# A change to a kernel

A Trainium2 kernel in raw Bass. Each change is traced through the code before it is run; then its result is given, and at the end why.

## The inputs

From the reference program:

~~~python
kernel_name = 'mk_macaron_d1_jaxref_r4_3b79d4'
_drawn_inputs = setup_inputs
def setup_inputs(seed: int=0):
    np.random.seed(seed)
    _w = jnp.asarray
    def _L0_attn_setup():
        import jax, jax.numpy as jnp
        import numpy as np
        from jax import lax
        B, T, HID, NH = (4, 512, 256, 16)
        D = HID // NH
        LN_EPS = 1e-05
        NORM_EPS = 1e-06
        key = jax.random.key(seed)
        ks = jax.random.split(key, 3)
        s = 0.02
        return {'x': jax.random.normal(ks[0], (B, T, HID), jnp.float32), 'ln_g': jnp.ones((HID,), jnp.float32), 'ln_b': jnp.zeros((HID,), jnp.float32), 'w_qkvb': jax.random.normal(ks[1], (HID, 4 * HID), jnp.float32) * s, 'b_qkvb': jnp.zeros((4 * HID,), jnp.float32), 'w_out': jax.random.normal(ks[2], (HID, HID), jnp.float32) * s, 'b_out': jnp.zeros((HID,), jnp.float32)}
    _L0_attn_in = _L0_attn_setup()
    def _L0_ffn_setup():
        import jax, jax.numpy as jnp
        import numpy as np
        D_IN, D_HID = (256, 1024)
        def _ternary(key, shape):
            return jax.random.randint(key, shape, -1, 2).astype(jnp.float32)
        def _tlin(x, w, s):
            return jnp.einsum('bsi,oi->bso', x, w) * s
        key = jax.random.key(seed)
        ks = jax.random.split(key, 12)
        inv = lambda fan: 1.0 / np.sqrt(fan).astype(np.float32)
        return {'x': jax.random.normal(ks[0], (4, 512, D_IN), dtype=jnp.float32), 'w1_w': _ternary(ks[1], (D_HID, D_IN)), 'w1_s': jax.random.uniform(ks[2], (D_HID,), dtype=jnp.float32) * inv(D_IN), 'w2_w': _ternary(ks[3], (D_HID, D_IN)), 'w2_s': jax.random.uniform(ks[4], (D_HID,), dtype=jnp.float32) * inv(D_IN), 'h1_w': _ternary(ks[5], (D_HID, D_HID)), 'h1_s': jax.random.uniform(ks[6], (D_HID,), dtype=jnp.float32) * inv(D_HID), 'h2_w': _ternary(ks[7], (D_HID, D_HID)), 'h2_s': jax.random.uniform(ks[8], (D_HID,), dtype=jnp.float32) * inv(D_HID), 'w3_w': _ternary(ks[9], (D_IN, D_HID)), 'w3_s': jax.random.uniform(ks[10], (D_IN,), dtype=jnp.float32) * inv(D_HID)}
    _L0_ffn_in = _L0_ffn_setup()
    _d = {'L0_attn_x': _L0_attn_in['x'], 'L0_attn_ln_g': _L0_attn_in['ln_g'], 'L0_attn_ln_b': _L0_attn_in['ln_b'], 'L0_attn_w_qkvb': _L0_attn_in['w_qkvb'], 'L0_attn_b_qkvb': _L0_attn_in['b_qkvb'], 'L0_attn_w_out': _L0_attn_in['w_out'], 'L0_attn_b_out': _L0_attn_in['b_out'], 'L0_ffn_w1_w': _L0_ffn_in['w1_w'], 'L0_ffn_w1_s': _L0_ffn_in['w1_s'], 'L0_ffn_w2_w': _L0_ffn_in['w2_w'], 'L0_ffn_w2_s': _L0_ffn_in['w2_s'], 'L0_ffn_h1_w': _L0_ffn_in['h1_w'], 'L0_ffn_h1_s': _L0_ffn_in['h1_s'], 'L0_ffn_h2_w': _L0_ffn_in['h2_w'], 'L0_ffn_h2_s': _L0_ffn_in['h2_s'], 'L0_ffn_w3_w': _L0_ffn_in['w3_w'], 'L0_ffn_w3_s': _L0_ffn_in['w3_s']}
    _x0 = _d['L0_attn_x']
    _d['L0_attn_x'] = jax.random.normal(jax.random.fold_in(jax.random.key(seed), 1), (4, 1024, 256), dtype=_x0.dtype)
    del _x0
    return _d
def setup_inputs(seed=0):
    import zlib
    import numpy as np
    out = dict(_drawn_inputs(seed))
    spreads = {'L0_attn_ln_g': (1.0, 0.2),
     'L0_attn_ln_b': (0.0, 0.1),
     'L0_attn_b_qkvb': (0.0, 0.1),
     'L0_attn_b_out': (0.0, 0.1)}
    factors = {}
    for name, (base, spread) in spreads.items():
        noise = np.random.default_rng([zlib.crc32(name.encode()), seed]).standard_normal(out[name].shape)
        drawn = base * np.exp(spread * noise) if base else spread * noise
        out[name] = jnp.asarray(drawn.astype(out[name].dtype))
    for name, factor in factors.items():
        out[name] = (out[name] * factor).astype(out[name].dtype)
    return out
~~~

## The kernel

This version passes the check below. Parts that the changes do not touch are left out, as marked.

~~~python
from contextlib import ExitStack
import concourse.bass as bass
from concourse import mybir
F32 = mybir.dt.float32
F16 = mybir.dt.float16
ALU = mybir.AluOpType
ACT = mybir.ActivationFunctionType
AX = mybir.AxisListType
P = 128
B, T, HID = 4, 1024, 256
NH, D = 16, 16
FF = 1024
LN_EPS = 1e-5
NORM_EPS = 1e-6
KT_IN = HID // P
KT_FF = FF // P
SLAB_T = 128
SLABS = T // SLAB_T
N = B * SLAB_T
C = 16
CH = SLAB_T // C
# ... lines 22 to 25 left out
ITEMS = GP * CH
RUNS = 2 * ITEMS
COLS = KT_IN * N
HALVES = 2
HCH = CH // HALVES
HRUNS = RUNS // HALVES
RING = 4
PAR = {}
for _name, _n in (("w1_s", KT_FF), ("w2_s", KT_FF), ("h1_s", KT_FF), ("h2_s", KT_FF), ("w3_s", KT_IN),
                  ("ln_g", KT_IN), ("ln_b", KT_IN), ("b_qkvb", 4 * KT_IN), ("b_out", KT_IN)):
    PAR[_name] = (sum(n for _, n in PAR.values()), _n)
NPAR = sum(n for _, n in PAR.values())
W_AT = {}
for _name, _n in (("w1", KT_IN * FF), ("w2", KT_IN * FF), ("h1", KT_FF * FF), ("h2", KT_FF * FF), ("w3", KT_FF * HID)):
    W_AT[_name] = (sum(n for _, n in W_AT.values()), _n)
W_COLS = sum(n for _, n in W_AT.values())
# ... lines 42 to 44 left out
W_DONE = {name: -(-(at + n) // W_PIECE) for name, (at, n) in W_AT.items()}
KK = [(t, t) for t in range(1, C)]
QK = [(t, t + 1) for t in range(C)]
KK_AT = [HRUNS * t * (t - 1) // 2 for t in range(C + 1)]
DOTS = HALVES * (len(KK) + len(QK))
DOT_KK = [h * len(KK) for h in range(HALVES)]
DOT_QK = [HALVES * len(KK) + h * len(QK) for h in range(HALVES)]
SPLITS = DOT_QK[1] - DOT_KK[1]
PAIR_BUFFERS, HALF_BUFFERS = 4, 3
L2, L3, LO = 2 * KT_FF, 2 * KT_FF + 4 * KT_FF, 2 * KT_FF + 8 * KT_FF
SLOTS = LO + KT_FF
FFN_BANKS = 4
FFN_S, FFN_V = 4 * KT_FF, KT_IN
FFN_U = FFN_S + FFN_V
# ... lines 59 to 66 left out
ATT_STEPS = STEP_KNORM + CH * CHUNK_STEPS + 1
TICKS = 2 * SLOTS
ACT_LAG, POOL_LAG = 2, 3
E_PROJ = [2, 3, 4, 5, 8, 9, 10, 11]
E_NORM, E_KROOT = 7, 10
# ... lines 72 to 98 stand in the diff
    return ATT_USES[:j + 1].count(who)
def dots_beside(c):
    if 1 <= c < HCH:
        return range(DOT_KK[1] + 5 * (c - 1), DOT_KK[1] + 5 * c)
    if c >= HCH:
        return range(DOT_QK[0] + 4 * (c - HCH), DOT_QK[0] + 4 * (c - HCH) + 4)
# ... lines 105 to 108 left out
DOT_TICK = {DOT_KK[0] + i: E_RETR[0] + 2 + 2 * i // 3 for i in range(len(KK))}
for _c in range(CH):
    DOT_TICK.update({q: E_RETR[_c] + 3 + 3 * i // 2 for i, q in enumerate(dots_beside(_c))})
DOT_TICK.update({DOT_QK[1] + i: E_STATE[-1] + 2 + i for i in range(len(QK))})
U_DOT, U_RETR = {}, {}
for _e in range(TICKS):
    for _c in range(CH):
        if _e == E_RETR[_c]:
            U_RETR[_c] = U_SCAN + len(U_DOT) + len(U_RETR)
    for _q in [q for q, e in DOT_TICK.items() if e == _e]:
        U_DOT[_q] = U_SCAN + len(U_DOT) + len(U_RETR)
U_OUT = U_SCAN + DOTS + CH
# ... lines 121 to 123 left out
def is_split(q):
    return DOT_KK[1] <= q < DOT_QK[1]
def dots_at(tick, split=None):
    return [q for q, e in DOT_TICK.items() if e == tick and split in (None, is_split(q))]
def dot(q):
    if q < DOT_QK[0]:
        h, j = divmod(q, len(KK))
        return (False, h) + KK[j]
    h, j = divmod(q - DOT_QK[0], len(QK))
    return (True, h) + QK[j]
def build(nc, x, w, wqkvb, wout, par, out):
    with ExitStack() as ctx:
# ... lines 136 to 154 left out
        X = sb("X", [P, RING, KT_IN, N])
        xc = sb("xc", [P, KT_IN, N])
        xn = sb("xn", [P, KT_IN, N])
        roots = sb("roots", [P, 2, N])
        feature_sum = roots[:, 1, :]
        xn_hi = sb("xn_hi", [P, KT_IN, N], F16)
        xn_lo = sb("xn_lo", [P, KT_IN, N], F16)
        gate = sb("gate", [P, 2, N])
# ... lines 163 to 190 left out
        x_loaded, par_loaded, att_w_loaded, w_staged, stored = (sem(n) for n in (
            "x_loaded", "par_loaded", "att_w_loaded", "w_staged", "stored"))
        masks_step, masks_ready, side_ready, consts_ready, u_zeroed, w_ready = (sem(n) for n in (
            "masks_step", "masks_ready", "side_ready", "consts_ready", "u_zeroed", "w_ready"))
        ln_summed, ln_filled, ln_read, ln_squared, ln_sq_summed, ln_inverted, ln_rooted, ln_normed = (sem(n) for n in (
            "ln_summed", "ln_filled", "ln_read", "ln_squared", "ln_sq_summed", "ln_inverted", "ln_rooted", "ln_normed"))
        ln_hi, ln_lo = sem("ln_hi"), sem("ln_lo")
        ffn_filled, ffn_read, ffn_added = sem("ffn_filled"), sem("ffn_read"), sem("ffn_added")
# ... lines 199 to 210 left out
        def weight(name, k, m):
            at, n = W_AT[name]
            width = HID if name == "w3" else FF
            a = at + k * width + m * P
            return w_sb[:, a:a + P]
        def slab(s):
            return X[:, bass.ds(s % RING, 1), :, :].rearrange("p s k n -> p (s k) n")
# ... lines 218 to 221 left out
        def at_chunk(ap, c):
            return ap.rearrange("p (g c b t) -> p g c b t", c=CH, b=2, t=C)[:, :, c, :, :]
# ... lines 224 to 231 left out
            return att_bank[U_RETR[c] % ATT_BANKS][:, 0:GB * 2 * C].rearrange("p (g w) -> p g w", w=2 * C)
        u_view = u_ps.rearrange("p (g n t) -> p g n t", n=4, t=C)[:, :, 0::3, :]
        def ffn_ps(off, j):
            return ffn_bank[(off + j) % FFN_BANKS][:, :]
        def pair(buf, q):
# ... lines 237 to 275 stand in the diff
        def by_itself(call, job, second, ln, ffn, lag=0):
            whole_norm(job, ln)
            for k in range(SLOTS):
                if second:
                    for part in [p for p, e in LN_SECOND.items() if e == k]:
                        ln(part, second)
                if k >= lag:
                    ffn(call, k - lag)
        @block.sync
        def _(sp):
            def load(s, slot):
                sp.dma_start(X[:, bass.ds(slot, 1), :, :], x[:, bass.ds(s, 1), :, :]).then_inc(x_loaded, 16)
            def store(s, slot):
                sp.dma_start(out[:, bass.ds(s, 1), :, :], X[:, bass.ds(slot, 1), :, :]).then_inc(stored, 16)
            def stage_piece(i):
                if i >= W_STAGES:
                    sp.wait_ge(w_ready, i - W_STAGES + 1)
                a = i % W_STAGES * W_PIECE
                sp.dma_start(stage[:, a:a + W_PIECE], w[:, i * W_PIECE:(i + 1) * W_PIECE]).then_inc(w_staged, 16)
                sp.wait_ge(w_staged, 16 * (i + 1))
            sp.dma_start(par_sb[:, :], par).then_inc(par_loaded, 16)
            load(0, 0)
            sp.wait_ge(x_loaded, 16)
            for i in range(W_PIECES):
                stage_piece(i)
                if i == 2:
                    load(1, 1)
            sp.dma_start(wqkvb_sb[:, :, :], wqkvb).then_inc(att_w_loaded, 16)
            sp.dma_start(wout_sb[:, :, :], wout).then_inc(att_w_loaded, 16)
# ... lines 305 to 319 stand in the diff
            pool.memset(average[:, :], 1.0 / HID).then_inc(masks_ready, 1)
            pool.memset(head_ones[:, :], 1.0).then_inc(masks_step, 1)
            pool.wait_ge(masks_step, 1)
            view = head_ones[:, :].rearrange("p (h i) -> p h i", i=D)
            pool.affine_select(out=view, in_=view, compare_op=ALU.is_ge, fill=0.0, base=0,
# ... lines 325 to 330 left out
            def ln(part, job):
                i, s, kind, n, _ = job
                if part == "sum":
                    if kind == "ffn1":
                        pool.wait_ge(x_loaded, s * 16 + 16)
# ... lines 336 to 349 stand in the diff
                if part == "low" and kind == "att":
# ... lines 351 to 357 stand in the diff
                pool.wait_ge(hid_hi_ready, n * UNITS + (u + 1))
                pool.tensor_tensor(hid_lo[layer % 2][:, m, :], hid[:, u % 3, :], hid_hi[layer % 2][:, m, :],
                                   ALU.subtract).then_inc(hid_lo_ready, 1)
            def ffn(call, k):
                n, _, _ = call
                if k < L2 and k % 2:
                    m = k // 2
                    pool.wait_ge(ffn_read, n * FFN_S + (2 * m + 2))
                    pool.tensor_tensor(hid[:, m % 3, :], hid[:, m % 3, :], gate[:, m % 2, :], ALU.mult).then_inc(hid_mixed, 1)
                    if m >= 1:
                        low(n, m - 1)
                elif k == L2:
                    low(n, KT_FF - 1)
                elif L2 <= k < LO and k % 8 == 7:
                    u = KT_FF + (k - L2) // 8 * 2
                    low(n, u)
                    low(n, u + 1)
            def make_pairs(s, q):
# ... lines 376 to 378 left out
                if q >= PAIR_BUFFERS:
                    if is_split(q - PAIR_BUFFERS):
                        pool.wait_ge(pairs_ready, s * DOTS + (q - PAIR_BUFFERS + 1))
# ... lines 382 to 390 left out
            def make_kz(s, c):
                if c >= 1:
                    pool.wait_ge(dstate_ready, s * CH + c)
                pool.wait_ge(k_turned, s * CH + (c + 1))
# ... lines 395 to 399 left out
            def attention(s, e):
                for q in dots_at(e + LOW_LEAD, True):
                    low_pairs(s, q)
                for split, lead in PAIR_LEAD.items():
                    for q in dots_at(e + lead, split):
                        make_pairs(s, q)
                for c in range(CH):
                    if e == E_RETR[c] + 6:
# ... lines 408 to 416 stand in the diff
            act.mul(w3_half[:, :], par_sb[:, PAR["w3_s"][0]:PAR["w3_s"][0] + KT_IN], 0.5).then_inc(consts_ready, 1)
            act.mul(ln_gain[:, :], par_sb[:, PAR["ln_g"][0]:PAR["ln_g"][0] + KT_IN],
                    (1.0 + LN_EPS) ** -0.5).then_inc(consts_ready, 1)
            act.wait_ge(consts_ready, 2)
            def ln(part, job):
# ... lines 422 to 429 stand in the diff
                    act.activation(r, r, ACT.Sqrt).then_inc(ln_rooted, 1)
                if part == "y_root" and kind == "att":
                    act.wait_ge(y_inverted, s * 1 + 1)
                    act.activation(roots[:, 0, :], roots[:, 0, :], ACT.Sqrt).then_inc(y_rooted, 1)
                if part == "apply":
                    act.wait_ge(ln_normed, i * 1 + 1)
                    if kind == "att":
                        for k in range(KT_IN):
                            act.activation(xn[:, k, :], xn[:, k, :], ACT.Identity, scale=ln_gain[:, k:k + 1],
                                           bias=p("ln_b", k)).then_inc(att_normed, 1)
                    else:
                        act.copy(xn_hi[:, :, :], xn[:, :, :]).then_inc(ln_hi, 1)
# ... lines 442 to 446 left out
            def ffn(call, k):
                n, off, _ = call
                if k < L2:
                    m = k // 2
                    act.wait_ge(ffn_filled, n * FFN_U + (k + 1))
                    if k % 2 == 0:
                        if m >= 2:
                            act.wait_ge(hid_mixed, n * KT_FF + (m - 1))
                        act.activation(gate[:, m % 2, :], ffn_ps(off, k), ACT.Silu, scale=p("w1_s", m)).then_inc(ffn_read, 1)
                    else:
                        if m >= 3:
                            act.wait_ge(hid_lo_ready, n * UNITS + (m - 2))
                        act.activation(hid[:, m % 3, :], ffn_ps(off, k), ACT.Copy, scale=p("w2_s", m)).then_inc(ffn_read, 1)
                        if m >= 1:
                            high(n, m - 1)
                elif k == L2:
                    high(n, KT_FF - 1)
                elif L2 <= k < LO and k % 8 == 7:
                    u = KT_FF + (k - L2) // 8 * 2
                    for i in range(2):
                        j = KT_FF + u + i
                        layer, m = divmod(u + i, KT_FF)
                        act.wait_ge(ffn_filled, n * FFN_U + (j + 1))
                        act.wait_ge(hid_lo_ready, n * UNITS + (u + i - 2))
                        act.activation(hid[:, (u + i) % 3, :], ffn_ps(off, j), ACT.Gelu,
                                       scale=p(("h1_s", "h2_s")[layer - 1], m)).then_inc(ffn_read, 1)
                    for i in range(2):
                        act.wait_ge(ffn_read, n * FFN_S + (KT_FF + u + i + 1))
                        high(n, u + i)
            def project(s, i):
                j, use = PROJ[i], U_PROJ[i]
                which, g = divmod(j, KT_IN)
                cols = slice(g * N, (g + 1) * N)
                ps = att_bank[use % ATT_BANKS][:, :]
                dest = (KQ[:, 1, cols], k_raw[:, cols], V[:, cols], beta[:, cols])[which]
                act.wait_ge(att_filled, s * ATT_U + (use + 1))
                if which == 1:
                    act.activation(k_sq[:, cols], ps, ACT.Square, bias=p("b_qkvb", j))
                act.activation(dest, ps, ACT.Sigmoid if which == 3 else ACT.Identity, bias=p("b_qkvb", j)).then_inc(att_read_s, 1)
# ... lines 486 to 490 left out
            def attention(s, e):
# ... lines 492 to 497 left out
                    act.wait_ge(att_step, s * ATT_STEPS + STEP_KNORM)
                    act.activation(k_sq[:, :], k_sq[:, :], ACT.Sqrt).then_inc(k_rooted, 1)
                for c in range(CH):
                    if e == E_RETR[c] + 2:
                        act.wait_ge(resid_taken, s * CH + (c + 1))
# ... lines 503 to 511 stand in the diff
            of_head = head_ones[:, :].rearrange("p (q b w) -> p q b w", b=2, w=D)[:, :, :, 0]
            nc.vector.tensor_reduce(quad_ones[:, :], of_head, AX.X, ALU.add).then_inc(side_ready, 1)
            nc.vector.tensor_reduce(side_ones[:, :], of_head.rearrange("p q b -> p b q"), AX.X, ALU.add).then_inc(side_ready, 1)
            nc.vector.tensor_scalar(head_minus[:, :], head_ones[:, :], -1.0, None, ALU.mult).then_inc(side_ready, 1)
            nc.vector.tensor_copy(head_ones16[:, :], head_ones[:, :]).then_inc(side_ready, 1)
# ... lines 517 to 524 left out
            def ln_center(job):
                i, s, _, _, ys = job
                if not is_zero(ys):
                    dve.wait_ge(y_added, ys * 1)
                dve.wait_ge(ln_filled, i * 2 + 1)
                nc.vector.tensor_tensor(xc[:, :, :], slab(s), both(ln_bank[:, :]), ALU.subtract).then_inc(ln_read, 1)
            def ln_offset(job):
                i, s, kind, _, _ = job
                dve.wait_ge(ln_filled, i * 2 + 2)
                if kind == "att":
                    nc.vector.tensor_scalar(roots[:, 1, :], ln_bank[:, :], LN_EPS * LN_EPS / (1 + LN_EPS), None, ALU.add).then_inc(att_offset, 1)
                nc.vector.tensor_scalar(roots[:, 0, :], ln_bank[:, :], LN_EPS, None, ALU.add).then_inc(ln_read, 1)
            def ln_recip(job, quarter=None):
                i, s, kind, _, _ = job
                if not quarter:
                    if kind == "att":
# ... lines 541 to 543 left out
                r = roots[:, 1 if kind == "att" else 0, :]
                if quarter is not None:
# ... lines 546 to 549 left out
            def ln_invert(job):
                ln_offset(job)
                ln_recip(job)
            def ln_part(job, part):
                if isinstance(part, str):
                    dict(center=ln_center, offset=ln_offset, invert=ln_invert, norm=ln_norm)[part](job)
                else:
                    ln_recip(job, part)
            def ln_norm(job):
                i, s, kind, _, ys = job
                dve.wait_ge(ln_rooted, i * 1 + 1)
                if not is_zero(ys):
                    dve.wait_ge(att_read_s, ys * AS - CH)
                r = roots[:, 1 if kind == "att" else 0, :]
                nc.vector.tensor_tensor(xn[:, :, :], xc[:, :, :], both(r), ALU.mult).then_inc(ln_normed, 1)
                if kind == "att":
                    dve.wait_ge(ln_read, i * 2 + 2)
                    nc.vector.reciprocal(roots[:, 0, :], roots[:, 0, :]).then_inc(y_inverted, 1)
            def ffn_out(call):
                n, off, s = call
                xs = slab(s)
                for m in range(KT_IN):
                    j = FFN_S + m
                    dve.wait_ge(ffn_filled, n * FFN_U + (j + 1))
                    nc.vector.scalar_tensor_tensor(xs[:, m, :], ffn_ps(off, j), w3_half[:, m:m + 1],
                                                   xs[:, m, :], ALU.mult, ALU.add).then_inc(ffn_added, 1)
# ... lines 576 to 590 left out
            def take_dots(s, q):
                of_q, h, t, w = dot(q)
                ps = packed(use(s, U_DOT[q])[:, 0:HRUNS * w], w)
                if not of_q:
                    nc.vector.tensor_tensor(packed(NK[:, h, KK_AT[t]:KK_AT[t + 1]], w), ps,
                                            half(beta[:, :], h)[:, :, :, t:t + 1].to_broadcast([P, GP, 2 * HCH, w]),
                                            ALU.mult).then_inc(att_read_v, 1)
                    return
                buf = half(V[:, :], 0)[:, :, :, 0:w] if q % 2 else packed(qk_u[:, 0:HRUNS * w], w)
                nc.vector.tensor_tensor(buf, ps, half(U[:, :], h)[:, :, :, 0:w], ALU.mult).then_inc(att_read_v, 1)
                dve.wait_ge(att_read_v, s * AV + reads("V", U_DOT[q]))
                summed = nc.vector.tensor_reduce(half(O_in[:, :], h)[:, :, :, t], buf, AX.X, ALU.add)
                if q == DOTS - 1:
                    summed.then_inc(att_step, 1)
            def chunk(s, c, beside, call, job):
# ... lines 606 to 617 left out
                if c >= 2:
                    dve.wait_ge(kz_ready, s * CH + (c - 1))
                nc.vector.transpose(KTr[:, c % 2, :, :], at_chunk(KQ[:, 0, :], c).rearrange("p g b t -> p g (b t)")).then_inc(k_turned, 1)
                resid = retr(c)[:, :, 0:C]
                dve.wait_ge(att_filled, s * ATT_U + (U_RETR[c] + 1))
                nc.vector.tensor_tensor(four(resid), at_chunk(V[:, :], c), four(resid), ALU.subtract).then_inc(resid_ready, 1)
                dve.wait_ge(resid_ready, s * CH + (c + 1))
                heads = terms[:, :, :, 0].rearrange("p t g -> p g t")
                nc.vector.tensor_tensor(four(heads), four(resid), at_chunk(beta[:, :], c), ALU.mult).then_inc(resid_taken, 1)
                dve.wait_ge(resid_taken, s * CH + (c + 1))
                step(nc.vector.tensor_copy(u_view[:, :, :, 0], four(terms[:, 0, :, 0:1])[:, :, :, 0]))
                for t in range(1, C):
                    if c == 0:
                        take_dots(s, DOT_KK[0] + t - 1)
                        dve.wait_ge(att_read_v, s * AV + reads("V", U_DOT[DOT_KK[0] + t - 1]))
                    last_step()
# ... lines 634 to 642 stand in the diff
                last_step()
                nc.vector.transpose(Uz[:, :, :, :].rearrange("p g b w -> p (g b w)"), u_ps).then_inc(u_ready, 1)
                for q in dots:
                    take_dots(s, q)
                beside("d")
                dve.wait_ge(dstate_ready, s * CH + (c + 1))
                nc.vector.tensor_tensor(state_bd[:, :, :].rearrange("p g (q w) -> p g q w", w=32),
                                        state_ps.rearrange("p (g w) -> p g w", w=32).unsqueeze(2).to_broadcast([P, GB, QUADS, 32]),
                                        head_ones[:, :].rearrange("p (q w) -> p q w", w=32).unsqueeze(1).to_broadcast([P, GB, QUADS, 32]),
                                        ALU.mult).then_inc(state_ready, 1)
# ... lines 653 to 661 stand in the diff
                if att_job:
                    ln_invert(att_job)
                xs = slab(s)
                for m in range(KT_IN):
                    ps = use(s, U_OUT + m)
                    nc.vector.scalar_tensor_tensor(xs[:, m, :], ps[:, :], p("b_out", m), xs[:, m, :],
# ... lines 668 to 673 stand in the diff
                ln_norm(job)
                if second:
                    for i in range(W_PIECES):
                        convert(i)
                    ln_center(second)
# ... lines 679 to 711 stand in the diff
                i = job[0]
                if part == "mean":
                    pe.wait_ge(ln_summed, i * 1 + 1)
                    if not is_zero(i):
                        pe.wait_ge(ln_read, i * 2)
                if part == "var":
                    pe.wait_ge(ln_sq_summed, i * 1 + 1)
                if part in ("mean", "var"):
                    nc.tensor.matmul(ln_bank[:, :], average[:, :], feature_sum, start=True, stop=True).then_inc(ln_filled, 1)
            def bank_free(call, j):
                n, _, _ = call
# ... lines 723 to 725 left out
                elif not is_zero(n):
                    if i + FFN_V >= 0:
                        pe.wait_ge(ffn_added, n * FFN_V + (i + 1))
                    else:
                        pe.wait_ge(ffn_read, n * FFN_S + (i + FFN_V + 1))
            def ffn(call, k, starting=False):
                n, off, _ = call
# ... lines 733 to 735 left out
                if k < L2:
# ... lines 737 to 740 left out
                    bank_free(call, k)
                    name = "w2" if up else "w1"
                    for kk in range(KT_IN):
                        for part, v in enumerate((xn_hi, xn_lo)):
                            mm = nc.tensor.matmul(ffn_ps(off, k), weight(name, kk, m), v[:, kk, :],
                                                  start=kk == 0 and part == 0, stop=kk == KT_IN - 1 and part == 1)
# ... lines 747 to 750 left out
                if kk == 0:
                    if pair == 0:
                        loaded(name)
                    for i in range(2):
                        bank_free(call, 2 * KT_FF + layer * KT_FF + 2 * pair + i)
                if pair == 0:
                    pe.wait_ge(hid_lo_ready, n * UNITS + (layer * KT_FF + kk + 1))
                for i in range(2):
                    j = 2 * KT_FF + layer * KT_FF + 2 * pair + i
                    for part, v in enumerate((hid_hi[layer % 2], hid_lo[layer % 2])):
                        mm = nc.tensor.matmul(ffn_ps(off, j), weight(name, kk, 2 * pair + i), v[:, kk, :],
                                              start=kk == 0 and part == 0, stop=kk == KT_FF - 1 and part == 1)
# ... lines 763 to 774 left out
            def project(s, i):
                ps, j = att_use(s, U_PROJ[i]), PROJ[i]
                for k in range(KT_IN):
                    mm = nc.tensor.matmul(ps[:, :], wqkvb_sb[:, k, j * P:(j + 1) * P], xn[:, k, :], start=k == 0, stop=k == KT_IN - 1)
                mm.then_inc(att_filled, 1)
            def dots(s, q):
                pe.wait_ge(pairs_ready, s * DOTS + (q + 1))
# ... lines 782 to 789 left out
            def retrieve(s, c):
                if c == 0:
                    pe.wait_ge(k_ready, s * KT_IN + KT_IN)
                pe.wait_ge(state_ready, s * CH + (c + 1))
                ps = att_use(s, U_RETR[c])
                for g in range(GB):
                    cols = KQ[:, :, :].rearrange("p w (i n) -> p w i n", n=32)[:, :, (g // 2) * CH + c, (g % 2) * C:(g % 2 + 1) * C]
                    mm = nc.tensor.matmul(ps[:, g * 2 * C:(g + 1) * 2 * C], state_bd[:, g, :], cols, start=True, stop=True)
                mm.then_inc(att_filled, 1)
            def update(s, c):
                pe.wait_ge(kz_ready, s * CH + (c + 1))
                pe.wait_ge(u_ready, s * CH + (c + 1))
# ... lines 802 to 805 left out
            def att_out(s):
                pe.wait_ge(o_ready, s * 1 + 1)
                for m in range(KT_IN):
                    ps = att_use(s, U_OUT + m)
                    for k in range(KT_IN):
                        mm = nc.tensor.matmul(ps[:, :], wout_sb[:, k, m * P:(m + 1) * P], O[:, k * N:(k + 1) * N], start=k == 0, stop=k == KT_IN - 1)
                    mm.then_inc(att_filled, 1)
            def attention(s, e):
# ... lines 814 to 823 left out
                for c in range(CH):
                    if e == E_RETR[c]:
                        retrieve(s, c)
                    if e == E_STATE[c]:
                        update(s, c)
                for q in dots_at(e):
                    dots(s, q)
                if e == E_OUT:
# ... lines 832 to 847 stand in the diff
    from concourse.bass_utils import run_bass_kernel_spmd
    def of(name):
        return np.asarray(inputs["L0_" + name])
    def rows(a):
        return np.ascontiguousarray(a.reshape(-1, P, a.shape[-1]).transpose(1, 0, 2))
    x = of("attn_x").reshape(2, 2, SLABS, CH, C, KT_IN, P)
    x = np.ascontiguousarray(x.transpose(6, 2, 5, 0, 3, 1, 4)).reshape(P, SLABS, KT_IN, N)
# ... lines 855 to 864 left out
    args = [nc.dram_tensor(f"in_{n}", list(a.shape), F32, kind="ExternalInput").ap() for n, a in arrays.items()]
    out = nc.dram_tensor("out", list(x.shape), F32, kind="ExternalOutput").ap()
    build(nc, *args, out)
    r = run_bass_kernel_spmd(nc, [{f"in_{n}": a for n, a in arrays.items()}], core_ids=[0])
    y = np.asarray(r.results[0]["out"]).reshape(P, SLABS, KT_IN, 2, CH, 2, C)
    return np.ascontiguousarray(y.transpose(3, 5, 1, 4, 6, 2, 0)).reshape(B, T, HID)
~~~

## The check

Each version is built for the chip and then run in the instruction-level simulator with its race detector on. The run must end, and the outputs must be finite and agree with the reference within bounds. A version can fail by a data race, a semaphore race, a deadlock, NaN or inf, wrong values, a read of memory that it has not written, or a refusal by the build. The simulator fills memory that was never written with NaN and refuses most reads of bytes that still belong to an earlier tile. The race detector takes semaphore waits and drains, with what follows from them, as order. Queue order serves between TensorE's matmuls and transposes, except in the row-tile case below; on another engine it does not order a compute instruction's write after an earlier compute instruction's read, whatever the distance. It also counts as data races, when nothing orders them, two engines on one PSUM bank and 32-partition quadrant, reads included; two matmuls from different row tiles of one tiling mode into one bank and quadrant; and two Pool instructions in which different Q7 cores both read or both write the same 16 partitions, the cores being counted from each operand's start partition. A wait on an engine's compute instruction covers its earlier compute instructions. Most reads of SBUF or PSUM bytes last written under another tensor's name are refused, padding included.

## Change 1, to the kernel above

~~~diff
--- before.py
+++ after.py
@@ -72,27 +72,66 @@
 E_RETR = [14] + [29 + 16 * c for c in range(CH - 1)]
 E_STATE = [E_RETR[0] + 13] + [e + 14 for e in E_RETR[1:]]
 E_OUT = 160
-LN_B = dict(sum=11, mean=12, square=15, sq_sum=16, var=19, root=25, apply=45, low=47)
-LN_NEXT = dict(sum=50, mean=53, square=61, sq_sum=62, var=65, root=109, apply=125, low=127)
 LN_ATT = dict(sum=129, mean=131, square=142, sq_sum=143, var=146, root=164, apply=168, y_root=172, low=174)
 LN_ATT_FIRST = dict(sum=-18, mean=-15, square=-13, sq_sum=-11, var=-9, root=-4, apply=-2, y_root=4, low=8)
-LN_LAST = dict(sum=0, mean=2, square=4, sq_sum=5, var=6, root=8, apply=13, low=13)
 LN_SECOND = dict(sum=46, mean=48, square=50, sq_sum=51, var=54, root=60, apply=70, y_root=75, low=80)
 QUARTERS = 4
-SOLVE_B = {8: "offset", 9: 0, 10: 1, 11: 2, 12: 3}
-BESIDE_B = {(1, "d"): "norm"}
-BESIDE_NEXT = {(2, "d"): "center", (3, "d"): "offset", (3, "r"): 0, (4, "d"): 1, (4, "r"): 2, (5, "d"): 3, (6, "d"): "norm"}
-BESIDE_ATT = {(7, "d"): "center"}
-OUT_CHUNK, OUT_STEP = 4, 15
-BOTH, ONE_FIRST, ONE_LAST = (TICKS, 0, 1, 1), (SLOTS, -18, 20, 18), (SLOTS, 0, 1, 17)
-def ticks_of(slot, kind):
-    slots, start, head_slots, head_ticks = kind
+def ln_ticks(c):
+    at = E_STATE[c] if c >= 0 else 13
+    return dict(sum=at - (9 if c >= 0 else 2), mean=at - (6 if c >= 0 else 1), square=at + 2, sq_sum=at + 3, var=at + 6,
+                root=at + (15 if c >= 0 else 12), apply=at + (20 if c >= 0 else 32), low=at + (22 if c >= 0 else 34))
+SOLVE_LN = {8: "offset", 9: 0, 10: 1, 11: 2, 12: 3}
+FFN_ORDER = [(1, 0), (1, 1), (1, 2), (1, 3), (2, 0), (2, 1), (1, 4), (2, 2), (1, 5), (2, 3), (1, 6), (1, 7), (2, 4), (2, 5), (2, 6), (2, 7)]
+CALLS = [(n, n % 2 * 2, s) for n, (_, s) in enumerate(FFN_ORDER)]
+CALL_OF = {which: n for n, which in enumerate(FFN_ORDER)}
+BOUNDS = [0, 154, 308, 458, 616, 774, 924, 1078, 1232]
+LN_OF_FFN = [{(1, 2): 2, (1, 3): 5}, {(2, 0): 2}, {(2, 1): -1, (1, 4): 4}, {(2, 2): 0, (1, 5): 5}, {(2, 3): 1, (1, 6): 5},
+             {(1, 7): 2}, {(2, 4): -1, (2, 5): 3}, {(2, 6): 0}]
+JOBS, JOB_AT = [], []
+def add_job(which, slab):
+    atts = sum(j[2] == "att" for j in JOBS)
+    kind = "att" if which == 0 else f"ffn{which}"
+    JOBS.append((len(JOBS), slab, kind, CALL_OF.get((which, slab)), atts))
+    return JOBS[-1]
+JOB_HEAD = [add_job(1, 0), add_job(1, 1)]
+for _s in range(SLABS):
+    JOB_AT.append([])
+    if _s == 0:
+        JOB_AT[_s].append((add_job(0, 0), None, LN_ATT_FIRST))
+    for _which, _c in LN_OF_FFN[_s].items():
+        JOB_AT[_s].append((add_job(*_which), _c, ln_ticks(_c)))
+    if _s < SLABS - 1:
+        JOB_AT[_s].append((add_job(0, _s + 1), CH, LN_ATT))
+JOB_TAIL = add_job(2, SLABS - 1)
+FIRST_TICK, FIRST_SLOTS = -18, 20
+def ticks_of(s, g):
+    k, slots = g - BOUNDS[s], BOUNDS[s + 1] - BOUNDS[s]
+    first = FIRST_SLOTS if s == 0 else 0
     def upto(x):
-        if x <= head_slots:
-            return start + x * head_ticks // head_slots
-        rest = TICKS - start - head_ticks
-        return start + head_ticks + (x - head_slots) * rest // (slots - head_slots)
-    return range(upto(slot), upto(slot + 1))
+        if x <= first:
+            return FIRST_TICK + x * -FIRST_TICK // first if first else 0
+        return (x - first) * TICKS // (slots - first)
+    return range(upto(k), upto(k + 1))
+def ends_in(s):
+    found = []
+    for n in range(1, len(CALLS) - 1):
+        last = n * SLOTS - 1
+        if BOUNDS[s] <= last < BOUNDS[s + 1]:
+            found.append((CALLS[n], ticks_of(s, last)[-1]))
+    return found
+def out_at(s):
+    found = {}
+    for call, tick in ends_in(s):
+        where = ("end", max(0, min(tick - E_STATE[-1] - 1, len(QK)))) if tick <= E_OUT else "end"
+        for c in reversed(range(CH)):
+            if tick <= (E_RETR[c + 1] - 1 if c < CH - 1 else E_STATE[c]):
+                where = (c, "r")
+            if tick <= E_STATE[c] - 1:
+                where = (c, "d")
+            if tick <= E_RETR[c] + 7:
+                where = (c, 11)
+        found[where] = call
+    return found
 def is_zero(v):
     return isinstance(v, int) and v == 0
 def reads(who, j):
@@ -237,39 +276,21 @@
             w = dot(q)[3]
             return buf[:, q % buf.shape[1], 0:HRUNS * w]
         block = ctx.enter_context(nc.Block())
-        FIRST, SECOND = (0, 0, 0), (1, 2, 1)
-        LAST2, LAST = (2 * SLABS - 2, 0, SLABS - 2), (2 * SLABS - 1, 2, SLABS - 1)
-        def calls_of(s):
-            return (s * 2, 0, s + 1), (s * 2 + 1, 2, s - 1)
-        def run(eng, alone, iteration, norm_only):
-            second = (1, 1, "ffn1", 1, 0)
-            alone(FIRST, (0, 0, "ffn1", 0, 0), second)
-            iteration(0, ONE_FIRST, SECOND, None, ((2, 0, "att", None, 0), None, (3, 2, "ffn1", 2, 1), None))
-            norm_only((4, 1, "att", None, 1))
-            with eng.Fori(1, SLABS - 2) as s:
-                a, b = calls_of(s)
-                iteration(s, BOTH, a, b, (None, (s * 3 + 2, s - 1, "ffn2", b[0], s + 1), (s * 3 + 3, s + 2, "ffn1", s * 2 + 2, s + 1),
-                                          (s * 3 + 4, s + 1, "att", None, s + 1)))
-            s = SLABS - 2
-            a, b = calls_of(s)
-            iteration(s, BOTH, a, b, (None, (s * 3 + 2, s - 1, "ffn2", b[0], s + 1), None, (s * 3 + 3, s + 1, "att", None, s + 1)))
-            iteration(s + 1, ONE_LAST, None, LAST2, (None, (s * 3 + 4, s, "ffn2", LAST2[0], s + 2), None, None))
-            alone(LAST, (s * 3 + 5, s + 1, "ffn2", LAST[0], s + 2), None)
-        def squares(job):
-            ys = job[4]
-            return gate if isinstance(ys, int) and ys == SLABS else xn
-        def in_order(s, kind, a, b, jobs, attention, ln, ffn, lag=0):
-            calls = [c for c in (a, b) if c]
-            for slot in range(kind[0]):
-                for tick in ticks_of(slot, kind):
-                    for job, at in zip(jobs, (LN_ATT_FIRST, LN_B if a else LN_LAST, LN_NEXT, LN_ATT)):
-                        if job:
-                            for part in [p for p, e in at.items() if e == tick]:
-                                ln(part, job)
+        def run(alone, iteration):
+            alone(CALLS[0], JOB_HEAD[0], JOB_HEAD[1])
+            for s in range(SLABS):
+                iteration(s)
+            alone(CALLS[-1], JOB_TAIL, None)
+        def in_order(s, attention, ln, ffn, lag=0):
+            for g in range(BOUNDS[s], BOUNDS[s + 1]):
+                for tick in ticks_of(s, g):
+                    for job, _, at in JOB_AT[s]:
+                        for part in [p for p, e in at.items() if e == tick]:
+                            ln(part, job)
                     attention(s, tick)
-                k = slot - lag
+                k = g - lag
                 if k >= 0:
-                    ffn(calls[k // SLOTS], k % SLOTS)
+                    ffn(CALLS[1 + k // SLOTS], k % SLOTS)
         def whole_norm(job, ln):
             for part in LN_SECOND:
                 ln(part, job)
@@ -305,15 +326,13 @@
             for s in range(2, RING):
                 sp.wait_ge(x_loaded, 16 * s)
                 load(s, s)
-            with sp.Fori(0, SLABS - RING) as s:
-                sp.wait_ge(ffn_added, (s * 2 + 4) * FFN_V)
+            for s in range(SLABS):
+                sp.wait_ge(ffn_added, (CALL_OF[2, s] + 1) * FFN_V)
                 store(s, s % RING)
-                sp.wait_ge(stored, (s + 1) * 16)
-                sp.wait_ge(x_loaded, s * 16 + 16 * RING)
-                load(s + RING, s % RING)
-            for s in range(SLABS - RING, SLABS):
-                sp.wait_ge(ffn_added, ((2 * s + 3 if s < SLABS - 2 else SLABS + s) + 1) * FFN_V)
-                store(s, s % RING)
+                if s + RING < SLABS:
+                    sp.wait_ge(stored, (s + 1) * 16)
+                    sp.wait_ge(x_loaded, s * 16 + 16 * RING)
+                    load(s + RING, s % RING)
             sp.wait_ge(stored, 16 * SLABS)
         @block.gpsimd
         def _(pool):
@@ -336,14 +355,13 @@
                     elif kind == "ffn2":
                         pool.wait_ge(att_read_v, (s + 1) * AV)
                     else:
-                        pool.wait_ge(ffn_added, (s + 1) * FFN_V if isinstance(s, int) and s < 2 else (s * 2 - 1) * FFN_V)
+                        pool.wait_ge(ffn_added, (CALL_OF[1, s] + 1) * FFN_V)
                     if not is_zero(i):
                         pool.wait_ge(ln_normed, i * 1)
                     pool.tensor_tensor(feature_sum.unsqueeze(1), slab(s)[:, 0:1, :], slab(s)[:, 1:2, :], ALU.add).then_inc(ln_summed, 1)
                 if part == "sq_sum":
                     pool.wait_ge(ln_squared, i * 1 + 1)
-                    sq = squares(job)
-                    pool.tensor_tensor(feature_sum, sq[:, 0, :], sq[:, 1, :], ALU.add).then_inc(ln_sq_summed, 1)
+                    pool.tensor_tensor(feature_sum, xn[:, 0, :], xn[:, 1, :], ALU.add).then_inc(ln_sq_summed, 1)
                 if part == "low" and kind != "att":
                     pool.wait_ge(ln_hi, n * 1 + 1)
                     pool.tensor_tensor(xn_lo[:, :, :], xn[:, :, :], xn_hi[:, :, :], ALU.subtract).then_inc(ln_lo, 1)
@@ -351,7 +369,7 @@
                     pool.wait_ge(y_rooted, s * 1 + 1)
                     pool.tensor_tensor(xc[:, :, :], xc[:, :, :], both(roots[:, 0, :]), ALU.mult).then_inc(y_scaled, 1)
                     pool.wait_ge(y_scaled, s * 1 + 1)
-                    resid = slab(s + RING)
+                    resid = slab(s)
                     pool.tensor_tensor(resid, resid, xc[:, :, :], ALU.add).then_inc(y_added, 1)
             def low(n, u):
                 layer, m = divmod(u, KT_FF)
@@ -408,9 +426,9 @@
                         make_kz(s, c)
             def alone(call, job, second):
                 by_itself(call, job, second, ln, ffn, POOL_LAG)
-            def iteration(s, kind, a, b, jobs):
-                in_order(s, kind, a, b, jobs, attention, ln, ffn, POOL_LAG)
-            run(pool, alone, iteration, lambda job: whole_norm(job, ln))
+            def iteration(s):
+                in_order(s, attention, ln, ffn, POOL_LAG)
+            run(alone, iteration)
         @block.scalar
         def _(act):
             act.wait_ge(par_loaded, 16)
@@ -422,8 +440,7 @@
                 i, s, kind, _, _ = job
                 if part == "square":
                     act.wait_ge(ln_read, i * 2 + 1)
-                    sq = squares(job)
-                    act.activation(sq[:, :, :], xc[:, :, :], ACT.Square).then_inc(ln_squared, 1)
+                    act.activation(xn[:, :, :], xc[:, :, :], ACT.Square).then_inc(ln_squared, 1)
                 if part == "root":
                     act.wait_ge(ln_inverted, i * 1 + 1)
                     r = roots[:, 1 if kind == "att" else 0, :]
@@ -503,9 +520,9 @@
                         act.copy(at_chunk(O[:, :], c), four(retr(c)[:, :, C:2 * C])).then_inc(att_read_s, 1)
             def alone(call, job, second):
                 by_itself(call, job, second, ln, ffn, ACT_LAG)
-            def iteration(s, kind, a, b, jobs):
-                in_order(s, kind, a, b, jobs, attention, ln, ffn, ACT_LAG)
-            run(act, alone, iteration, lambda job: whole_norm(job, ln))
+            def iteration(s):
+                in_order(s, attention, ln, ffn, ACT_LAG)
+            run(alone, iteration)
         @block.vector
         def _(dve):
             dve.wait_ge(masks_ready, 2)
@@ -634,9 +651,9 @@
                     step(nc.vector.tensor_tensor(four(terms[:, t, :, 1:t + 1]), nk_row(t, c), u_view[:, :, :, 0:t], ALU.mult))
                     last_step()
                     step(nc.vector.tensor_reduce(u_view[:, :, :, t], four(terms[:, t, :, 0:t + 1]), AX.X, ALU.add))
-                    if job and t in SOLVE_B:
-                        ln_part(job, SOLVE_B[t])
-                    if call and t == OUT_STEP:
+                    if job and t in SOLVE_LN:
+                        ln_part(job, SOLVE_LN[t])
+                    if call and t == 11:
                         ffn_out(call)
                     if dots and t in TAKE_STEPS:
                         take_dots(s, dots.pop(0))
@@ -653,9 +670,12 @@
                 nc.vector.tensor_copy(at_chunk(U[:, :], c), u_view).then_inc(u_saved, 1)
                 dve.wait_ge(u_saved, s * CH + (c + 1))
                 beside("r")
-            def att_out(s, att_job):
-                for q in range(DOT_QK[1], DOTS):
-                    take_dots(s, q)
+            def att_out(s, att_job, outs):
+                for i in range(len(QK) + 1):
+                    if ("end", i) in outs:
+                        ffn_out(outs["end", i])
+                    if i < len(QK):
+                        take_dots(s, DOT_QK[1] + i)
                 dve.wait_ge(att_step, (s + 1) * ATT_STEPS)
                 dve.wait_ge(att_read_s, s * AS + AS)
                 nc.vector.tensor_tensor(O[:, :], O[:, :], O_in[:, :], ALU.add).then_inc(o_ready, 1)
@@ -668,6 +688,8 @@
                                                    ALU.add, ALU.add).then_inc(att_read_v, 1)
                 if att_job:
                     ln_norm(att_job)
+                if "end" in outs:
+                    ffn_out(outs["end"])
             def alone(call, job, second):
                 ln_center(job)
                 ln_invert(job)
@@ -679,33 +701,44 @@
                     ln_invert(second)
                     ln_norm(second)
                 ffn_out(call)
-            def norm_only(job):
-                ln_center(job)
-                ln_invert(job)
-                ln_norm(job)
-            def iteration(s, kind, a, b, jobs):
-                first_att, b_job, next_job, att_job = jobs
-                if first_att:
-                    norm_only(first_att)
-                if not a:
-                    ln_center(b_job)
-                    ln_invert(b_job)
+            def iteration(s):
+                outs = out_at(s)
+                att_job = None
+                for job, c, _ in JOB_AT[s]:
+                    if c is None:
+                        ln_center(job)
+                        ln_invert(job)
+                        ln_norm(job)
+                    if c == CH:
+                        att_job = job
                 key_invert(s)
-                if not a:
-                    ln_norm(b_job)
                 key_scale(s)
-                if a and b:
-                    ln_center(b_job)
+                for job, c, _ in JOB_AT[s]:
+                    if c == -1:
+                        ln_center(job)
                 dve.wait_ge(att_read_s, s * AS + 6)
                 for c in range(CH):
+                    solving, closing = [], []
+                    for job, at, _ in JOB_AT[s]:
+                        if at == c - 1:
+                            solving.append(job)
                     def beside(gap, c=c):
-                        for job, parts in ((b_job if a else None, BESIDE_B), (next_job, BESIDE_NEXT), (att_job, BESIDE_ATT)):
-                            if job and (c, gap) in parts:
-                                ln_part(job, parts[c, gap])
-                    chunk(s, c, beside, a if c == OUT_CHUNK and b else None, b_job if c == 0 and a else None)
-                att_out(s, att_job)
-                ffn_out(b or a)
-            run(dve, alone, iteration, norm_only)
+                        if gap == "d" and (c, "d") in outs:
+                            ffn_out(outs[c, "d"])
+                        for job, at, _ in JOB_AT[s]:
+                            if at is None:
+                                continue
+                            if gap == "d" and at == c and at < CH - 1:
+                                ln_center(job)
+                            if gap == "d" and at == CH and c == CH - 1:
+                                ln_center(job)
+                            if at == c - 1 and gap == ("r" if at >= 0 else "d"):
+                                ln_norm(job)
+                        if gap == "r" and (c, "r") in outs:
+                            ffn_out(outs[c, "r"])
+                    chunk(s, c, beside, outs.get((c, 11)), solving[0] if solving else None)
+                att_out(s, att_job, outs)
+            run(alone, iteration)
         @block.tensor
         def _(pe):
             def ln(part, job):
@@ -832,16 +865,16 @@
                     att_out(s)
             def alone(call, job, second):
                 by_itself(call, job, second, ln, lambda c, k: ffn(c, k, second is not None))
-            def iteration(s, kind, a, b, jobs):
+            def iteration(s):
                 if is_zero(s):
                     pe.wait_ge(att_w_loaded, 32)
-                in_order(s, kind, a, b, jobs, attention, ln, ffn)
+                in_order(s, attention, ln, ffn)
             pe.wait_ge(masks_ready, 2)
             pe.wait_ge(side_ready, 5)
             pe.wait_ge(u_zeroed, 1)
             pe.wait_ge(state_ready, 1)
             nc.tensor.matmul(state_ps, state_bd[:, 0, :], state_bd[:, 0:2, :].rearrange("p g w -> p (g w)"), start=True, stop=True)
-            run(pe, alone, iteration, lambda job: whole_norm(job, ln))
+            run(alone, iteration)
 def kernel(**inputs):
     import numpy as np
     import concourse.bacc as bacc
~~~

### Trace

1. The diff, in order.
- Schedule constants: `LN_B`, `LN_NEXT`, `LN_LAST` go; `ln_ticks`, `FFN_ORDER`, `CALLS`, `BOUNDS`, `JOB_AT`, `ticks_of(s, g)`, `out_at` arrive.
- `run`/`in_order`: Fori becomes an unrolled python loop; `squares` is removed, so squares always go to `xn`.
- sync: stores wait `(CALL_OF[2, s] + 1) * FFN_V`.
- Pool: the attention sum waits `(CALL_OF[1, s] + 1) * FFN_V`; `resid = slab(s)`.
- ACT: square writes `xn`.
- Vector: `ffn_out` positions, `att_out` with outs, norms by chunk.
- PE: `iteration(s)`.

2. Call numbering. FFN_ORDER gives (1,0)=0, (1,1)=1, (1,2)=2, (1,3)=3, (2,0)=4, (2,1)=5, (1,4)=6, (2,2)=7, (1,5)=8, (2,3)=9, (1,6)=10, (1,7)=11, (2,4)=12, (2,5)=13, (2,6)=14, (2,7)=15. `SLOTS` = LO + KT_FF = 16+64+8 = 88 (L2=16, L3=48, LO=80). In-loop calls 1..14 take 14*88 = 1232 slots, which equals `BOUNDS[-1]`. `TICKS` = 176. Call n ends at g = n*88−1: 87, 175, 263, 351, 439, 527, 615, 703, 791, 879, 967, 1055, 1143, 1231.

3. Job order. JOBS: 0 (1,0), 1 (1,1), 2 att0; slab 0: 3 (1,2) c2, 4 (1,3) c5, 5 att1; slab 1: 6 (2,0) c2, 7 att2; slab 2: 8 (2,1) c−1, 9 (1,4) c4, 10 att3; slab 3: 11 (2,2) c0, 12 (1,5) c5, 13 att4; slab 4: 14 (2,3) c1, 15 (1,6) c5, 16 att5; slab 5: 17 (1,7) c2, 18 att6; slab 6: 19 (2,4) c−1, 20 (2,5) c3, 21 att7; slab 7: 22 (2,6) c0; tail 23. FFN job order equals call order, so `ln_hi`/`ln_lo` count by n. `atts` for job 3 is 1 after att0: yes.

4. Does `is_zero(ys)` hold for att0? It is added with atts=0, so no wait on `y_added`. Att1 has ys=1: center waits `y_added` ≥ 1. `ln_norm` waits `att_read_s >= ys*AS - CH`: with ys = s+1, that means attention of slab s has made its projections read. Job 3 has ys 1, as slab 0 runs: matches the old (s+1).

5. Does each norm come early enough for its call's first matmul? The call starts at g=(n−1)*88. Slab 0: BOUNDS 0..154, first 20 slots over 18 ticks, then 134 slots over 176 ticks. Call 2 starts at k=88: tick 68*176//134 = 89. Job 3 at c=2: E_RETR = 14,29,45,61,77,93,109,125; E_STATE = 27,43,59,75,91,107,123,139. `low` = 59+22 = 81 ≤ 89. Call 3 starts g=176, slab 1, k=22, tick 22*176//154 = 25; job 4 is c=5 in slab 0, complete by tick 129. But job 4's apply overwrites `xn_hi` while call 2 reads it? Call 2 reads `xn_hi` in its first 16 slots: g 88..103, ending tick 84*176//134=110; job 4's apply is at 127. It fits. However, att1's LN_ATT follows at sum 129: job 4's low is 129. For Pool the sum must wait `ln_normed`; the loop issues job 4's low in JOB_AT order before att1's sum at tick 129. Job 4's `low` at tick 129 reads `xn`; att1's square writes `xn` at 142. The ordering wait from ACT is `ln_read >= i*2+1`, after `ln_filled`, after `ln_summed`, after Pool's earlier low. Closed.

6. Slab 1: job 6 (2,0), c2, low 81; call 4 starts g=264, k=110, tick 125. Fine. Att2 sum 129. Call 5 starts g=352, slab 2 k=44 of 150: tick 51; job 8 at c=−1: sum 11, low 13+34=47 ≤ 51. Call 6: g=440, k=132, tick 154; job 9 c4 low 113. But call 5 reads `xn_hi` ticks 51..~70; job 9 apply 111. Call 4 reads at ticks 125..143; slab 2 job 8 apply 45. Fine. Call 7: g=528, slab 3 k=70 of 158, tick 77; job 11 c0 low 49. Call 6 reads 154..172, done. Call 8: g=616, slab 4 k=0, tick 0; job 12 c5 low 129. Call 7 reads by 95, apply 127. Call 9: g=704, k=88 of 158, tick 98; job 14 c1 low 65. Call 8 reads ticks 0..17, apply 63. Call 10: g=792, slab 5 k=18 of 150, tick 21; job 15 slab 4 c5, low 129, call 9 reads to 98+17=115 ≤ apply 127. Call 11: g=880, k=106, tick 124; job 17 c2 apply 79. Call 12: g=968, slab 6 k=44 of 154, tick 50; job 19 low 47. Call 13: g=1056, k=132, tick 150; job 20 c3 low 97. Call 14: g=1144, slab 7 k=66 of 154, tick 75; job 22 low 49.

7. Does slab 0's att0 norm interfere with call 1? Call 1 starts g=0, tick −18, its 16 slots run over ticks −18..−5. Att0 sum −18, apply −2 on `xn` only. `xn_hi`/`xn_lo` stay; ln_hi not written. Constants unchanged there.

8. Input data dependences. `ffn2` job s waits `att_read_v >= (s+1)*AV`: att of s is complete. Job 6 (2,0) in slab 1: fine; job 8 (2,1) in slab 2, c−1: fine; (2,2) in slab 3; (2,3) in slab 4; (2,4) in slab 6, (2,5) slab 6, (2,6) slab 7. All later. AV counts reads, unaltered by `ffn_out`, which increments `ffn_added`. Attention s+1 needs call (1, s+1) added: att1 in slab 0 at sum 129, call 1 ends g=87: tick through ticks_of(0,87) = 67*176//134=88. Att2 in slab 1 needs call 2, ends g=175, k=21, tick ~25. Att3 in slab 2 needs call 3, ends g=263, slab 1. Att4 in slab 3 needs call 6: ends g=527 = k 69 of slab 3, tick 77. Att5 in slab 4 needs call 8: g=703, k=87, tick ~98. Center at (7,"d") waits the bank fill. Call 8's out: tick is range(upto(87), upto(88))[-1]; upto(88)=88*176//158=98, so 97; c reversed: c=7 d ≤138, ... c=5: retr 93+7=100 → (5,11); c=4: r ≤ 92 no. So (5,11). Before (7,d). Att6 slab 5 needs call 10: g=879, k=105, upto(106)=124, tick 123: c=6: r ≤124 → (6,"r"); d ≤122 no. Fine, before (7,d). Att7 slab 6 needs call 11, g=967, slab 6 k=43, tick 49.

9. Could a DVE wait form a cycle? At (6,"r") DVE waits call 10's last fills, issued by PE at slots ending tick 123, behind PE attention work at ticks ≤123. Update of c=6 is at E_STATE 123, before the FFN in that tick, and DVE has done `dstate_ready` for c=6 first. PE retrieve 7 at 125. Closed. In `(c,11)` outs: tick ≤ E_RETR+7, update c at E_RETR+14 (E_RETR+13 for c=0) lies later, dots ticks before that may need DVE reads of banks: for c=5, tick 97 includes dots placed at E_RETR[5]+3..; dots need `att_use` frees, ATT_BANKS lines are left out. DVE takes dots with `t in TAKE_STEPS` in the chunk, also left out; a dot needs an old bank freed. Similar placements existed at `OUT_STEP` 15.

10. Empty tick range: `ticks_of(s, last)[-1]` raises if upto(k)=upto(k+1). With rest slots 134..158 against 176 ticks, each slot gains at least one tick, since 176/158 > 1. Closed. Two ends in one `where` would lose one: slab 0: 87 only (154 bound). Slab 1: 175, 263; k=21 and 109. Slab 2 (308–457): 351, 439. Slab 3 (458–615): 527, 615, the latter at k=157, last tick 175 > 160 → "end". Slab 4: 703. Slab 5: 791 (k=17), 879. Slab 6: 967, 1055 (k=131, upto(132)=150, 149: ("end", 9)). Slab 7 (1078–1231): 1143, 1231 → "end". Slab 4: 791 ≥774 is slab 5. Total 1+2+2+2+1+2+2+2=14. All distinct.

11. ("end", i) and att_out: call 5 ends g=439, k=131 of 150, upto(132)=154, tick 153: ("end", 13). Slab 2. PE dots at 141+i: dot 11 at tick 152, 12 at 153 ahead of the FFN slot at that tick. DVE takes 13 dots before ffn_out. Good; ffn_out needs nothing of PE's later dots. bank_free for call 6 needs `ffn_added` of call 5 after it. DVE: att_job LN_ATT offset comes later, var at 146. Fine.

12. "end" call with att_job: slab 3's call 7 out comes after `ln_norm(att_job)`; PE's call 7 ends at tick 175, after LN_ATT ticks. Call 8's third and fourth slots at slab 4 wait `ffn_added` of 7. Closed. E_OUT 160 att_out on PE precedes it.

13. Solving: `solving` takes jobs with at==c−1, including at = −1 at c=0, and att0 with at None: None == c−1 is false. c=CH jobs: at=8 never c−1 ≤ 6. c=5 → center at (5,d), offset and quarters in chunk 6, norm (6,"r"). root tick 107+15=122 lies before. For c=−1: center before key wait, solve in chunk 0, norm at (0,"d"). Center after `key_scale`, sum tick 11. The roots buffer: `roots[:,0]` is used by att y_* at 172 of the prior slab; next job offset writes `roots[:,0]` in chunk 0 onward; Pool's y multiplication reads it, y_added follows, and center waits `y_added >= ys`. For slab 2 job 8, ys=3: att0, att1, att2 all scaled: `y_added` reaches 3. Good.

14. LN sum on Pool for job 8 at tick 11 waits `att_read_v`; the att2 y parts at 172/174 come first. `feature_sum` aliases `roots[:,1]`; att norm reads it and the sum waits `ln_normed >= i`. Fine.

15. Does `slab(s + RING)` matter? `resid = slab(s)` is the same slot mod 4. `bass.ds(s % RING, 1)` with an int is as used before at ints. X ring: the `ffn1` sum waits on `x_loaded`. Load of slab 4 into slot 0 follows store of slab 0, needing call 4 added: g=439? No: call n ends n*88−1, so call 4 ends g=351, slab 2 k=43, tick 50. Job 9 (1,4) sum at E_STATE[4]−9=82, slab 2. Slab 5 needs call 5 (tick 153 of slab 2); job 12 in slab 3 c5. Slab 6 needs call 7, (slab 3 end); job 15 in slab 4. Slab 7 needs call 9: g=791, slab 5 k=17, tick 20; job 17 at sum 50, slab 5. All earlier, no cycle.

16. Job 6's LN in slab 1's iteration, and the DVE reading `slab(s)` for center of ffn1 without an `x_loaded` wait: `ln_filled` derives from the Pool wait. Store order versus in-place writes: store s waits both final adds. `x_loaded` increments remain serial.

17. `sq` in `xn`: old code used `gate` only for the job with ys==SLABS, the tail and (2,6). Now the square writes `xn` at slab 7 job 22 and the tail. Job 22 has ys 8; projections of slab 7 read `xn` by PE. ACT square waits `ln_read >= i*2+1`; job 22's center is at (0,"d"), after `att_read_s >= s*AS+6`, which counts six of eight projections. E_PROJ last tick is 11. Is the write by ACT after the last PE reads? ACT itself runs `project` for all eight, at ticks ≤ roughly 13, waiting `att_filled`, before the square at tick 29. Closed by that wait. For c=−1 (jobs 8, 19), square is at tick 15, while ACT's projection reads trail E_PROJ 11; the exact ACT tick is in lines left out, though the old `LN_B` also had square=15 with `xn` and the same E_PROJ. Pool's low for att at tick 174 works on `xc`, not `xn`.

18. Tail job 23, ys 8: center waits `y_added >= 8`, reached by att0..att7. FFN waits: its sum needs `att_read_v` 8*AV. `ln_norm` waits `att_read_s >= 8*AS-CH`. Call 14's reads of `xn_hi` before the tail's `apply` copy: ACT apply needs `ln_normed`, and lag order put ACT through call 14's gates, which wait `ffn_filled` up to L2. Closed.

19. Key data race on `xn_hi`: ACT apply at tick e is preceded by ACT ffn slots up to that tick minus lag 2; call 7's gate reads end k=15. ACT at apply 127 has waited `ffn_filled` for call 7. `xn_lo` on Pool has `ffn_read` waits likewise. Call 9: gates end at k=15 tick 115 plus lag 2, apply 127. Closed. Call 2: 110 against 127.

20. Forecast: the riskiest new access is `act.activation(xn[:, :, :], xc..., ACT.Square)` for slab 7's job 22, ordered by ACT's projection wait `act.wait_ge(att_filled, s * ATT_U + (use + 1))`. Call order, ring reuse and drain positions agree; residual doubt lies in the bank lines left out. A pass is forecast.

Verdict before the run: it passes the check (chance of passing: 77 in 100).

### Result

The version passed the check. It also gave the right result on a Trainium2 chip.

## Why change 1 passed

A near version deadlocked:

~~~text
DeadlockException: Deadlock detected!
simulate(): machine quiescent with 46 timeline(s) still parked — deadlock:
  core 0 I-1300: parked on SemWait { wait: SyncWait { sync_type: semaphore, id: 122, ant_name: Some("ffn_read"), wait_mode: sem_ge_imm, wait_value: Some(196), wait_reg: None }, receive_overhead_ns: 35 }
  core 0 I-17202: parked on SemWait { wait: SyncWait { sync_type: semaphore, id: 123, ant_name: Some("ffn_added"), wait_mode: sem_ge_imm, wait_value: Some(11), wait_reg: None }, receive_overhead_ns: 29 }
[cut]
~~~

From that version to this one:

~~~diff
--- before.py
+++ after.py
@@ -123,7 +123,7 @@
     found = {}
     for call, tick in ends_in(s):
-        where = "end"
+        where = ("end", max(0, min(tick - E_STATE[-1] - 1, len(QK)))) if tick <= E_OUT else "end"
         for c in reversed(range(CH)):
-            if tick <= E_RETR[c + 1] - 1 if c < CH - 1 else tick <= E_STATE[c] + 1:
+            if tick <= (E_RETR[c + 1] - 1 if c < CH - 1 else E_STATE[c]):
                 where = (c, "r")
             if tick <= E_STATE[c] - 1:
@@ -671,7 +671,10 @@
                 dve.wait_ge(u_saved, s * CH + (c + 1))
                 beside("r")
-            def att_out(s, att_job):
-                for q in range(DOT_QK[1], DOTS):
-                    take_dots(s, q)
+            def att_out(s, att_job, outs):
+                for i in range(len(QK) + 1):
+                    if ("end", i) in outs:
+                        ffn_out(outs["end", i])
+                    if i < len(QK):
+                        take_dots(s, DOT_QK[1] + i)
                 dve.wait_ge(att_step, (s + 1) * ATT_STEPS)
                 dve.wait_ge(att_read_s, s * AS + AS)
@@ -686,4 +689,6 @@
                 if att_job:
                     ln_norm(att_job)
+                if "end" in outs:
+                    ffn_out(outs["end"])
             def alone(call, job, second):
                 ln_center(job)
@@ -733,7 +738,5 @@
                             ffn_out(outs[c, "r"])
                     chunk(s, c, beside, outs.get((c, 11)), solving[0] if solving else None)
-                att_out(s, att_job)
-                if "end" in outs:
-                    ffn_out(outs["end"])
+                att_out(s, att_job, outs)
             run(alone, iteration)
         @block.tensor
~~~

The place most likely to break was call 5's drain. Call 5 ends at g=439, slot 131 of slab 2, tick 153. Call 6 then begins, and its third job (j=2) likely reuses the bank of call 5's first output: `pe.wait_ge(ffn_added, n * FFN_V + (i + 1))` gives 11 at n=6, i=-2, the message's value. That slot is 134, tick 157, ahead of PE's `att_out` at `E_OUT = 160`.

In the near version `where = "end"` put `ffn_out` after the whole Vector `att_out`, which waits for the output matmuls that PE issues only at tick 160. So PE waited on Vector and Vector on PE. The parked `ffn_read` 196 = 6*32+4 is likely Pool, waiting for call 6's m=1. The message names neither engine.

Now `("end", max(0, min(tick - E_STATE[-1] - 1, len(QK))))` gives `("end", 13)`: 13 dots, which PE issues at ticks 141 to 153, are taken, then `ffn_out(outs["end", i])` runs. Call 12 (tick 149) gets `("end", 9)`. Calls 7 and 14 end at tick 175, past `E_OUT`, so plain "end" is safe.

The rule comes from the code and the message: a drain must precede any Vector wait on work that PE issues after the matmul needing that drain.

The trace in hindsight. The forecast was right. Step 11 decided it, with 10 and 12: `("end", 13)` sits behind dot 12 at tick 153. It did not follow call 6 to slot 134 or name the cycle through `E_OUT`, which the near version hit. Step 20 called the `Square` into `xn` the riskiest access, while the near failure lay in the drain position.

Some numbers are false by one. Step 8: "k 69 of slab 3, tick 77"; `upto(69)` = 76 and `upto(70)` = 77, so the tick is 76. The conclusion stands. Steps 5 and 6, and 19 after them, take the exclusive end of a tick range as its last tick: call 2's reads of `xn_hi` end at tick 109, not 110, call 8's at 16, not 17, and call 9's at 114, not 115. Each is earlier than stated, so those conclusions stand too.

Steps 9 and 17 leaned on left-out lines (`ATT_BANKS`, ACT's projection ticks). The pass settles those doubts for the simulator, and the chip's result was right too.

To carry over. When a change moves where one engine drains a shared PSUM bank, find the producer's first matmul that waits on that drain, and check that every earlier wait on the draining engine that needs the producer's work, directly or through other engines, is met by work the producer issues before that matmul.
